# A change to a kernel

A Trainium2 kernel in raw Bass. Each change is traced through the code before it is run; then its result is given, and at the end why.

## The inputs

The reference program's inputs, by name, type and shape:

~~~text
L0_attn_hidden_states: float32 [4, 256, 512]
L0_attn_Wq: float32 [4096, 512]
L0_attn_bq: float32 [4096]
L0_attn_Wk: float32 [1024, 512]
L0_attn_bk: float32 [1024]
L0_attn_Wv: float32 [1024, 512]
L0_attn_bv: float32 [1024]
L0_attn_Wo: float32 [512, 4096]
L0_attn_M: float32 [8, 128, 128]
L0_attn_z: float32 [8, 128]
L0_ffn_W_base: float32 [512, 512]
L0_ffn_b_base: float32 [512]
L0_ffn_W_router: float32 [8, 512]
L0_ffn_A: float32 [8, 16, 512]
L0_ffn_B: float32 [8, 512, 16]
L1_attn_in_proj_w: float32 [18560, 512]
L1_attn_conv_w: float32 [10240, 1, 4]
L1_attn_conv_b: float32 [10240]
L1_attn_dt_bias: float32 [128]
L1_attn_A_log: float32 [128]
L1_attn_D: float32 [128]
L1_attn_norm_w: float32 [8192]
L1_attn_out_proj_w: float32 [512, 8192]
L1_ffn_W_up: float32 [512, 512]
L1_ffn_gate_w: float32 [4, 512]
L1_ffn_expert_bias: float32 [4]
L1_ffn_lora_A: float32 [4, 8, 512]
L1_ffn_lora_B: float32 [4, 512, 8]
~~~

## The kernel

This version passes the check below. Parts that the changes do not touch are left out, as marked.

~~~python
import concourse.bass as bass
import numpy as np
from concourse import mybir
from contextlib import ExitStack
F32 = mybir.dt.float32
F32R = mybir.dt.float32r
ALU = mybir.AluOpType
ACT = mybir.ActivationFunctionType
AX = mybir.AxisListType
P = 128
TOKENS, DIM = 1024, 512
NT = TOKENS // P
KT = DIM // P
HALF = 512
SEQS, CHUNKS = 4, 2
LN_EPS = 1e-5
AH, AG = 8, 4
DEN_EPS = 1e-6
SH, SP_, SG = 128, 64, 8
GH = SH // SG
UH = GH // 2
CT = UH * SP_ // P
INTER = SH * SP_
CONV_TILES = 2 + 2 * CT
PROJ_TILES = 2 + 4 * CT
TAPS = 4
# ... lines 27 to 29 left out
UNITS = SG * 2
UNIT = 2 * NT * UH + SEQS * UH
STEPS = 2 * NT
ORDER = [14, 10, 11, 15, 12, 13, 16, 17, 6, 0, 1, 7, 2, 3, 4, 5, 8, 9]
LEAD = 8
W_BUFS, WO_BUFS, ROW_BUFS = 3, CT, 4
# ... lines 36 to 40 left out
def mixer_kernel(nc, x_in, wq, bq, wo, mt, z, ffn0, ffn1, w_in, w_dt, par, dt_bias, a_log, w_out, out):
    sems = []
    with ExitStack() as ctx:
# ... lines 44 to 48 left out
        units_dram = nc.dram_tensor("units", (UNITS, P, UNIT), F32, kind="Internal").ap()
        bank = ctx.enter_context(nc.psum_tensor("bank", [P, 8, HALF], F32))
# ... lines 51 to 55 left out
        xdt = sb("xdt", [P, 2, UH * SP_])
        ssm_norm = Norm(nc, ctx, sems, "pn", x, ident, bank, xn=xdt)
        with ExitStack() as inner:
# ... lines 59 to 63 left out
            front_block(nc, front_sems, x, xh, xl, ident, bank, x_in, wq, bq, wo, mt, z, w, ssm_norm, w_bufs, w_in, w_sems)
# ... lines 65 to 69 left out
    def __init__(self, nc, ctx, sems, tag, x, ident, bank, xn=None):
        self.x, self.ident, self.bank = x, ident, bank
        def sb(name, shape, dt=F32):
            return ctx.enter_context(nc.sbuf_tensor(f"{tag}_{name}", shape, dt))
        def sem(name):
            return taken(nc, sems, (f"{tag}_{name}"))
# ... lines 76 to 103 left out
def turn_idle(nc, bank, ident, count, spare=7):
# ... lines 105 to 110 left out
def front_block(nc, sems, x, xh, xl, ident, bank, x_in, wq, bq, wo, mt, z, w, next_norm, w_bufs,
                w_in, w_sems):
    with ExitStack() as ctx:
        def sb(name, shape, dt=F32):
            return ctx.enter_context(nc.sbuf_tensor("a_" + name, shape, dt))
        def sem(name):
            return taken(nc, sems, ("a_" + name))
# ... lines 118 to 128 left out
        mt_sb = sb("mt", [P, AH, P])
# ... lines 130 to 148 left out
        wa_h, wa_l, wb_h, wb_l, b_h, b_l, bias_sb = *w.a[1:], *w.base[1:], *w.b[1:], w.bias
# ... lines 150 to 209 left out
        with nc.Block() as block:
            @block.sync
            def _(sp):
# ... lines 213 to 216 left out
                with nc.allow_non_contiguous_dma("first query head's bias of each group"):
                    sp.dma_start(bq_sb[:, :], bq[:, 0:AH * AG:AG]).then_inc(small_loaded, 16)
                sp.dma_start(z_sb[:, :], z).then_inc(small_loaded, 16)
                sp.dma_start(mt_sb[:, :, :], mt).then_inc(small_loaded, 16)
# ... lines 221 to 293 left out
            def _(act):
# ... lines 295 to 317 left out
                def elu_parts(h, hf):
# ... lines 319 to 323 left out
                    nc.scalar.activation(expq[:, cols], q, ACT.Relu, bias=bq_neg[:, h:h + 1],
                                         scale=-1.0).then_inc(act_chain, 1)
                    act.wait_ge(act_chain, n_half)
                    nc.scalar.activation(expq[:, cols], expq[:, cols], ACT.Exp, scale=-1.0)
                    nc.scalar.activation(reluq[:, cols], q, ACT.Relu, bias=bq_sb[:, h:h + 1]).then_inc(q_read, 1)
# ... lines 329 to 340 left out
                for slot in range(2):
                    nc.scalar.activation(mo_h[:, slot, 0, ZC:], z_sb[:], ACT.Copy).then_inc(z_hi, 1)
# ... lines 343 to 360 left out
                def scale_out(t):
# ... lines 362 to 365 left out
                    nc.scalar.activation(scaled_slot(t), bank[:, out_bank(AH - 1, t), :], ACT.Copy,
                                         scale=rden[:, (AH - 1) % 2, t:t + 1]).then_inc(scaled, 1)
# ... lines 368 to 370 left out
                def exponential(hf):
                    tiles = slice(hf * HT, (hf + 1) * HT)
                    act.wait_ge(logits_ready, hf + 1)
                    nc.scalar.activation(sel[:, 0, tiles, :], sel[:, 0, tiles, :], ACT.Exp).then_inc(probs_ready, 1)
# ... lines 375 to 414 left out
            def _(dve):
# ... lines 416 to 433 left out
                def scale(n, hf):
# ... lines 435 to 448 left out
                for hf in range(2):
                    statistics(hf)
                    scale(n, hf)
# ... lines 452 to 483 left out
                for i in range(1, AH + 2):
                    for t in range(NT):
                        if t in (1, 3) and i <= AH:
                            form_s(i - 1, t // 2)
                        if t == 4 and i == 1:
                            for slot in range(2):
                                dve.wait_ge(z_hi, slot + 1)
                                nc.vector.tensor_tensor(mo_l[:, slot, 0, ZC:], z_sb[:], f(mo_h[:, slot, 0, ZC:]),
# ... lines 492 to 509 left out
                def over(v):
                    return v.unsqueeze(2).to_broadcast([P, HT, E_N])
                def choose(hf):
# ... lines 513 to 516 left out
                    ranks = rank_of[:].unsqueeze(1).to_broadcast([P, HT, E_N])
# ... lines 518 to 543 left out
                    for t in range(hf * HT, (hf + 1) * HT):
                        nc.vector.tensor_tensor(hw[:, t, :].rearrange("p (e r) -> p e r", e=E_N),
                                                hl[:, t, 0:ER].rearrange("p (e r) -> p e r", e=E_N),
                                                sel[:, 1, t, :].unsqueeze(2).to_broadcast([P, E_N, E_RANK]),
# ... lines 548 to 565 left out
                scale(en, 0)
# ... lines 567 to 575 left out
                scale(en, 1)
# ... lines 577 to 591 left out
                scale(next_norm, 0)
# ... lines 593 to 604 left out
            def _(pe):
# ... lines 606 to 636 left out
                def out(h, t):
                    slot, tok, first = h % 2, slice(t * P, (t + 1) * P), out_bank(h, t)
                    high, low = sh[:, slot, tok], sl[:, slot, tok]
                    if h >= FUSED:
                        last = three_pass(nc, bank[:, first, :], high, low, mo_h[:, slot, :, 0:ZC],
                                          mo_l[:, slot, :, 0:ZC], True, True)
                    else:
                        three_pass(nc, bank[:, first, 0:ZC + AH], high, low, mo_h[:, slot, 0, :], mo_l[:, slot, 0, :],
                                   True, True)
                        last = three_pass(nc, bank[:, first + 1, 0:ZC], high, low, mo_h[:, slot, 1, 0:ZC],
                                          mo_l[:, slot, 1, 0:ZC], True, True)
                    last.then_inc(out_done, 1)
                pe.wait_ge(ident_ready, 1)
                for hf in range(2):
# ... lines 651 to 653 left out
                    for i in range(2):
# ... lines 655 to 659 left out
                        elif hf == 1:
# ... lines 661 to 714 left out
                def base(t):
# ... lines 716 to 719 left out
                    elif t < HT:
# ... lines 721 to 784 left out
class ExpertWeights:
    def __init__(self, nc, ctx, sems, tag, w_base, w_a, w_router, w_b, bias, experts, rank):
        self.nc, self.sources = nc, (w_base, w_a, w_router, w_b, bias)
# ... lines 788 to 793 left out
        self.bias = sb("bias", [P, bias.shape[-1]])
# ... lines 795 to 800 left out
    def load(self, sp):
        w_base, w_a, w_router, w_b, bias = self.sources
# ... lines 803 to 807 left out
        sp.dma_start(self.bias[:], bias.to_broadcast([P, bias.shape[-1]])).then_inc(self.loaded, 16)
# ... lines 809 to 820 left out
        last = three_pass(nc, bank[:, 2 * (j % 2) + hf, :], w_h[:, j % 2, k, :], w_l[:, j % 2, k, :],
                          xh[:, k, cols], xl[:, k, cols], k == 0, k == KT - 1)
    return last
def ssm_block(nc, ctx, sems, cleared, w_sems, n, x_saved, ident, bank, acc, xh, xl, xdt, w_bufs, w_in, w_dt, par, dt_bias, a_log, w_out,
# ... lines 825 to 827 left out
    def sem(name):
        return taken(nc, sems, ("m_" + name))
    CW = UH * P
    XW = UH * SP_
# ... lines 832 to 837 left out
    cb = sb("cb", [P, NT, P])
    cb_across = sb("cb_across", [P, SEQS, P])
    mt = sb("mt", [P, ROW_BUFS, UH, P])
# ... lines 841 to 859 left out
    packed = acc[:].rearrange("p t d -> p (t d)")[:, 0:UNITS * UNIT].rearrange("p (u c) -> p u c", u=UNITS)
    bias = sb("bias", [P, 1])
# ... lines 862 to 887 left out
    turned_a = mt[0:AE, 0, :, :].rearrange("p h l -> p (h l)").rearrange("p (a c) -> p a c", a=2)
    hw = mt[:, 1, :, :].rearrange("p h l -> p (h l)")[:, 0:NT * 3 * ER].rearrange("p (t c) -> p t c", t=NT)
# ... lines 890 to 921 left out
    packed_ready = sem("packed_ready")
# ... lines 923 to 929 left out
    pool_built = sem("pool_built")
    conv_par_ready = sem("conv_par_ready")
    dn_par_ready = sem("dn_par_ready")
    w_loaded, w_hi, w_split = w_sems
    wo_loaded = [sem(f"wo_loaded{i}") for i in range(WO_BUFS)]
    wo_hi = sem("wo_hi")
    wo_split = sem("wo_split")
    rows_loaded = [sem(f"rows_loaded{i}") for i in range(ROW_BUFS)]
    e_loaded = [sem(f"e_loaded{i}") for i in range(2)]
    unit_loaded = [sem(f"unit_loaded{i}") for i in range(2)]
    load_begun = sem("load_begun")
    proj_done = sem("proj_done")
    first_tap = sem("first_tap")
    conv_done = sem("conv_done")
    silu_done = sem("silu_done")
    gate_done = sem("gate_done")
    clamped = sem("clamped")
    decay_ready = sem("decay_ready")
    mt_ready = sem("mt_ready")
    cb_first_done = sem("cb_first_done")
    cb_last_done = sem("cb_last_done")
    cb_ready = sem("cb_ready")
    cb_across_done = sem("cb_across_done")
    cb_across_ready = sem("cb_across_ready")
    x_turned = sem("x_turned")
    xdt_ready = sem("xdt_ready")
    xdd_ready = sem("xdd_ready")
    diag_done = sem("diag_done")
    off_done = sem("off_done")
    off_ready = sem("off_ready")
    dx_added = sem("dx_added")
    y_ready = sem("y_ready")
    sq_ready = sem("sq_ready")
# ... lines 963 to 969 left out
    acc_added = sem("acc_added")
# ... lines 971 to 1004 left out
    TILES = PROJ_TILES
    is_conv = [j < 2 + CT or 2 + 2 * CT <= j < 2 + 3 * CT for j in ORDER]
    conv_index = {n: sum(is_conv[:n]) for n in range(TILES) if is_conv[n]}
    gate_index = {n: n - sum(is_conv[:n]) for n in range(TILES) if not is_conv[n]}
# ... lines 1009 to 1015 left out
    def at(g, s):
        return g * STEPS + (s + 1 + STEPS)
    def pair(g, s):
        return g * (STEPS // 2) + (s // 2 + 1 + STEPS // 2)
    def tile_at(g, m):
        return g * TILES + (m + 1 + TILES)
    def conv_at(g, m):
        return g * CONVS + ((m // TILES) * CONVS + conv_index[m % TILES] + 1 + CONVS)
    def gate_at(g, m):
        return g * GATES + ((m // TILES) * GATES + gate_index[m % TILES] + 1 + GATES)
    def wo_at(g, half, k):
        return g * (2 * CT) + (half * CT + k + 1)
    def own(kind):
        return kind != "lead"
# ... lines 1030 to 1033 left out
    def paired(kind, s):
        return not (kind == "last" and s >= NT)
    def masked_in(kind, s):
        if not own(kind):
            return []
        if paired(kind, s):
            return [s - 1, s] if s % 2 == 1 else []
        return [s]
    def made_in(kind, s):
        if not own(kind):
            return []
        if not paired(kind, s):
            return [s]
        return [s - 1] if behind(kind, s - 1) else []
    def made_last(kind, s):
        return kind == "last" and s == NT - 1
    def sum_bank(g, s):
        return 2 if g == LAST and s == STEPS - 1 else 7
    def across_bank(kind, s):
        return 7 if paired(kind, s) else 5
    def normal(g, s):
        return g + s // STEPS, s % STEPS
    def has_tile(kind, m):
        return kind != "last" if m >= LEAD else kind != "lead"
    def place(m):
        j = ORDER[m % TILES]
        if j < 2:
            return gate[:, 0, 2 + j, :]
        half, j = (0, j - 2) if j < 2 + 2 * CT else (1, j - 2 - 2 * CT)
        return xc[:, half, j, :] if j < CT else gate[:, half, j - CT, :]
    def conv_par(m):
        j = ORDER[m % TILES]
        return (j if j < 2 + CT else j - CT) * (TAPS + 1)
    def both(m):
        return bank[:, 2 * (m % 2):2 * (m % 2) + 2, :]
    def spread(values):
        return values.unsqueeze(2).to_broadcast([P, UH, SP_])
    LAST = SG - 1
# ... lines 1072 to 1077 left out
        return (6, 7, 1, 3)[t - HT]
    def norm_x(t):
        return (xdt[:, 0, :], xdt[:, 1, :], xdd[:], zg[:].rearrange("p c l -> p (c l)"))[t - HT]
    def run(step, prepare):
        for s in range(NT, STEPS):
            prepare(s)
            step(-1, s, "lead")
        for g in range(SG):
            kind = "first" if g == 0 else "last" if g == SG - 1 else "middle"
            for s in range(STEPS):
                step(g, s, kind)
    with nc.Block() as block:
        @block.sync
        def _(sp):
            sp.wait_ge(cleared, 1)
            sp.dma_start(dt_raw, w_dt.rearrange("p k h -> p (k h)")).then_inc(dt_loaded, 16)
            for counted in (clamped, decay_ready, mt_ready, x_turned, xdt_ready, diag_done, y_ready, sq_ready,
                            sq_summed, z_ready, zh_ready, zl_ready, out_done, acc_added):
                sp.sem_inc(counted, STEPS)
            for counted in (xdd_ready, off_done, off_ready):
                sp.sem_inc(counted, STEPS // 2)
            for counted in (first_tap, conv_done, silu_done):
                sp.sem_inc(counted, LEAD_CONVS)
            sp.sem_inc(gate_done, LEAD_GATES)
            sp.sem_inc(proj_done, LEAD)
            def load_tile(g, m):
                n = m % TILES
                src = w_in[g + (m // TILES + (1 if n >= LEAD else 0)), ORDER[n]]
                sp.dma_start(w_raw[:, m % W_BUFS, :, :], src).then_inc(w_loaded[m % W_BUFS], 16)
            def load_rows(g, s):
                g, s = g + s // STEPS, s % STEPS
                src = ncs_units[g, s // NT, s % NT].rearrange("h s -> (h s)")
                sp.dma_start(mt[:, s % ROW_BUFS, :, :].rearrange("p h s -> p (h s)"),
                             src.unsqueeze(0).to_broadcast([P, CW])).then_inc(rows_loaded[s % ROW_BUFS], 16)
            def load_e(g, s):
                g, s = g + s // STEPS, s % STEPS
                b, slot = s % NT // CHUNKS, s // 2 % 2
                for part in range(2):
                    sp.dma_start(e[part * SP_:(part + 1) * SP_, slot, :, :],
                                 ecs_units[g, s // NT, part, :, b].unsqueeze(0).to_broadcast([SP_, CT, P])
                                 ).then_inc(e_loaded[slot], 16)
# ... lines 1119 to 1122 left out
            def load_experts():
                sp.wait_ge(z_ready, at(LAST, NT - 1))
                sp.wait_ge(w_split, tile_at(LAST, LEAD - 1))
# ... lines 1126 to 1130 left out
                sp.dma_start(bias_sb, e_bias.to_broadcast([P, E_N])).then_inc(ew_loaded, 16)
            def load_residual():
                sp.wait_ge(x_stored, 16)
                sp.wait_ge(z_ready, at(LAST, NT - 1))
# ... lines 1135 to 1137 left out
            sp.dma_start(bias[:], dt_bias).then_inc(bias_loaded, 16)
# ... lines 1139 to 1146 left out
            def prepare(s):
# ... lines 1148 to 1151 left out
                if s == 13:
                    sp.wait_ge(ncs_stored, 16)
                    for row in range(ROW_BUFS):
                        load_rows(0, row)
                if s == 14:
                    sp.wait_ge(exps_ready, 1)
                    sp.dma_start(ecs_dram, ecs[:].rearrange("p a b -> p (a b)")).then_inc(ecs_stored, 16)
                    sp.wait_ge(packed_ready, 3)
                    sp.dma_start(units_dram.rearrange("u p c -> p u c"), packed).then_inc(units_stored, 16)
# ... lines 1161 to 1164 left out
            def step(g, s, kind):
# ... lines 1166 to 1168 left out
                if kind == "last" and s == NT + ROW_BUFS:
                    load_residual()
                if own(kind) and t == 2 and (half == 0 or kind != "last"):
# ... lines 1172 to 1174 left out
                for done in masked_in(kind, s):
                    if ahead(kind, done + ROW_BUFS):
                        sp.wait_ge(diag_done, at(g, done))
                        load_rows(g, done + ROW_BUFS)
# ... lines 1179 to 1183 left out
                for made in made_in(kind, s) + ([s] if made_last(kind, s) else []):
                    if made % 2 == 1 and ahead(kind, made + 4):
                        sp.wait_ge(y_ready, at(g, made))
                        load_e(g, made + 4)
                if own(kind) and t == 3 and (half == 0 or kind != "last"):
                    sp.wait_ge(xdt_ready, at(g, NT * half))
# ... lines 1190 to 1196 left out
        def _(pool):
# ... lines 1198 to 1213 left out
            def to_chunk_end(g, s):
                g, s = g + s // STEPS, s % STEPS
                half, t = divmod(s, NT)
                pool.wait_ge(xdt_ready, at(g, s))
                pool.wait_ge(unit_loaded[half], (g + 1) * 16)
                pool.wait_ge(off_done, pair(g, s - 2))
                first = 2 * NT * UH + t // CHUNKS * UH
                nc.gpsimd.tensor_tensor(xdd[:].rearrange("p (h c) -> p h c", h=UH),
                                        xdt[:, s % 2, :].rearrange("p (h c) -> p h c", h=UH),
                                        spread(unit[:, half, first:first + UH]), ALU.mult).then_inc(xdd_ready, 1)
            def split_and_square(g, s):
# ... lines 1225 to 1229 left out
                pool.wait_ge(sq_ready, at(g, s))
# ... lines 1231 to 1235 left out
            def step(g, s, kind):
# ... lines 1237 to 1248 left out
                if kind == "last" and s == NT:
                    pool.wait_ge(z_ready, at(LAST, NT - 1))
                    pool.wait_ge(w_split, tile_at(LAST, LEAD - 1))
# ... lines 1252 to 1273 left out
            pool.wait_ge(sq_summed, at(LAST, STEPS - 1))
# ... lines 1275 to 1278 left out
        def _(act):
            def w_high(g, m):
                act.wait_ge(w_loaded[m % W_BUFS], (g * (TILES // W_BUFS) + (m // W_BUFS + 5)) * 16)
                nc.scalar.activation(w_h[:, m % 2, :, :], w_raw[:, m % W_BUFS, :, :], ACT.Copy).then_inc(w_hi, 1)
            def evict(g, m):
                act.wait_ge(proj_done, tile_at(g, m))
                n = m % TILES
                src, dst = both(m).rearrange("p a c -> p (a c)"), place(m)
                free = NT - 1 if n >= LEAD else -1
                if is_conv[n]:
                    act.wait_ge(conv_par_ready, g + (2 if n >= LEAD else 1))
                    act.wait_ge(z_ready if ORDER[n] < 2 else y_ready, at(g, free))
                    w = conv_par(m)
                    nc.scalar.activation(dst, src, ACT.Identity, bias=par_conv[:, w + TAPS:w + TAPS + 1],
                                         scale=par_conv[:, w + TAPS - 1:w + TAPS]).then_inc(first_tap, 1)
                else:
                    if ORDER[n] in (8, 9):
                        act.wait_ge(cb_last_done, g + m // TILES + 2)
                        act.wait_ge(cb_across_done, g + m // TILES + 2)
                    else:
                        act.wait_ge(z_ready, at(g, free))
                    nc.scalar.activation(dst, src, ACT.Silu).then_inc(gate_done, 1)
            def silu(g, m):
                act.wait_ge(conv_done, conv_at(g, m))
                nc.scalar.activation(place(m), place(m), ACT.Silu).then_inc(silu_done, 1)
            def decay(g, s):
                g, s = g + s // STEPS, s % STEPS
                half, t = divmod(s, NT)
                act.wait_ge(rows_loaded[s % ROW_BUFS], (g * (STEPS // ROW_BUFS) + (s // ROW_BUFS + 1)) * 16)
                act.wait_ge(unit_loaded[half], (g + 1) * 16)
                for h in range(UH):
                    own_row = unit[:, half, NT * UH + t * UH + h:NT * UH + t * UH + h + 1]
                    last = nc.scalar.activation(mt[:, s % ROW_BUFS, h, :], mt[:, s % ROW_BUFS, h, :], ACT.Relu,
                                                bias=own_row)
                last.then_inc(clamped, 1)
                act.wait_ge(clamped, at(g, s))
                slot = mt[:, s % ROW_BUFS, :, :]
                nc.scalar.activation(slot, slot, ACT.Exp, scale=-1.0).then_inc(decay_ready, 1)
            def wo_high(g, half, k):
                act.wait_ge(wo_loaded[k % WO_BUFS], (g * (2 * CT // WO_BUFS) + ((half * CT + k) // WO_BUFS + 1)) * 16)
                act.wait_ge(out_done, at(g, half * NT - 1))
                act.wait_ge(dn_par_ready, g + 1)
                nw = 2 * CT + half * CT + k
                nc.scalar.activation(wo_h[:, k, :], wo_raw[:, k % WO_BUFS, :], ACT.Identity,
                                     scale=par_dn[:, nw:nw + 1]).then_inc(wo_hi, 1)
            tiles = slice(HT, NT)
            act.wait_ge(cleared, 1)
            act.wait_ge(n.var_ready, 2)
            nc.scalar.activation(n.small[:, 1, tiles], n.small[:, 0, tiles], ACT.Sqrt).then_inc(n.sd_ready, 1)
            act.wait_ge(dt_loaded, 16)
            nc.scalar.activation(dt_h, dt_raw.rearrange("p (k h) -> p k h", k=KT), ACT.Copy).then_inc(dt_hi, 1)
            for t in range(HT, NT):
                act.wait_ge(n.turned, t + 1)
                nc.scalar.activation(xh[:, :, t * P:(t + 1) * P],
                                     bank[:, norm_bank(t), :].rearrange("p (k c) -> p k c", k=KT),
                                     ACT.Copy).then_inc(n.hi_ready, 1)
            def prepare(s):
                if s == NT:
                    act.wait_ge(bias_loaded, 32)
                    nc.scalar.activation(a_pos[:], alog[:], ACT.Exp).then_inc(a_ready, 1)
                    for hf in range(2):
                        cols = slice(hf * HALF, (hf + 1) * HALF)
                        act.wait_ge(dt_mm, hf + 1)
                        nc.scalar.activation(abs_exp[:, cols], bank[:, 4 + hf, :], ACT.Abs,
                                             bias=bias[:, 0:1]).then_inc(abs_ready, 1)
                        act.wait_ge(abs_ready, hf + 1)
                        nc.scalar.activation(abs_exp[:, cols], abs_exp[:, cols], ACT.Exp, scale=-1.0).then_inc(e_ready, 1)
                        nc.scalar.activation(positive[:, cols], bank[:, 4 + hf, :], ACT.Relu,
                                             bias=bias[:, 0:1]).then_inc(positive_ready, 1)
                if s == 13:
                    act.wait_ge(ncs_ready, 1)
                    v = ncs.rearrange("p (b c s) -> p b c s", b=SEQS, c=CHUNKS)
                    nc.scalar.activation(ecs[:], v[:, :, 1, :], ACT.Exp, scale=-1.0)
                    for b in range(SEQS):
                        last = nc.scalar.activation(end[:, b, :], v[:, b, 0, :], ACT.Exp, bias=neg_last[:, b:b + 1])
                    last.then_inc(exps_ready, 1)
            def square_and_high(g, s):
                act.wait_ge(y_ready, at(g, s))
                act.wait_ge(sq_summed, at(g, s - 1))
                nc.scalar.activation(ysq[:], y[:], ACT.Square).then_inc(sq_ready, 1)
# ... lines 1359 to 1361 left out
            def step(g, s, kind):
                half, t = divmod(s, NT)
                for m in EARLY[s]:
                    if has_tile(kind, m) and not (kind == "last" and s == NT):
# ... lines 1366 to 1368 left out
                if kind == "lead" and s == NT + 2:
# ... lines 1370 to 1372 left out
                    nc.scalar.activation(series, square, ACT.Copy, scale=1.0 / 13.0).then_inc(square_ready, 1)
                if own(kind) and t == 1:
                    for k in range(CT):
                        wo_high(g, half, k)
                    if paired(kind, s):
# ... lines 1378 to 1382 left out
                if s == STEPS - 1 and kind != "last":
                    act.wait_ge(cb_across_done, g + 2)
                    act.wait_ge(off_done, pair(g, s))
# ... lines 1386 to 1389 left out
                if paired(kind, s) and t != 1:
                    for made in made_in(kind, s):
                        square_and_high(g, made)
                for m in EARLY[s]:
                    if has_tile(kind, m) and is_conv[m % TILES]:
# ... lines 1395 to 1402 left out
                if not paired(kind, s):
# ... lines 1404 to 1408 left out
                if kind == "last" and s == NT + 1:
                    act.wait_ge(ew_loaded, 112)
                    act.wait_ge(proj_done, tile_at(LAST, LEAD - 1))
# ... lines 1412 to 1417 left out
                if kind == "last" and s == STEPS - 2:
                    act.wait_ge(crs_ready, 1)
                    for t in (2, 3):
                        nc.scalar.activation(acc[:, t, :], acc[:, t, :], ACT.Identity,
                                             scale=csmall[:, 5, t:t + 1]).then_inc(scaled, 1)
# ... lines 1423 to 1430 left out
            def high(t):
                act.wait_ge(y_ready, at(LAST, STEPS - 1))
# ... lines 1433 to 1435 left out
            def normalise_by_act(t):
                act.wait_ge(scale_ready, 1)
                act.wait_ge(xn_turned, t - HT + 1)
                nc.scalar.activation(xn[:, t % HT, :], acc[:, t, :], ACT.Identity, bias=n.small[:, 4, t:t + 1],
                                     scale=n.small[:, 5, t:t + 1]).then_inc(xn_by_act, 1)
# ... lines 1441 to 1448 left out
            def lora_high(hf):
                act.wait_ge(hw_turned, hf + 1)
                act.wait_ge(out_done, at(LAST, STEPS - 1))
# ... lines 1452 to 1473 left out
        def _(dve):
# ... lines 1475 to 1540 left out
                if s == 12:
                    dve.wait_ge(ones_ready, 1)
                    for t in range(NT):
                        cols = slice(t * P, (t + 1) * P)
                        last = nc.vector.tensor_tensor_scan(ncs[:, cols], ones_row, adt[:, cols], 0.0, ALU.mult, ALU.add)
                    link(last)
                    v = ncs.rearrange("p (b c s) -> p b c s", b=SEQS, c=CHUNKS)
                    nc.vector.tensor_scalar(neg_last[:], v[:, :, 0, P - 1], -1.0, None, ALU.mult).then_inc(ncs_ready, 1)
            def prepare_turned(s):
                if s == 13:
                    heads = NT * UH
                    dve.wait_ge(x_stored, 16)
                    dve.wait_ge(dt_turned, 1)
                    nc.vector.tensor_copy(packed[:, :, 0:heads].rearrange("p u (t h) -> p t u h", t=NT),
                                          bank[:, 4:6, :].rearrange("p a (q u h) -> p (a q) u h", u=UNITS, h=UH)
                                          ).then_inc(packed_ready, 1)
                    dve.wait_ge(rest_turned, 1)
                    nc.vector.tensor_scalar(packed[:, :, heads:2 * heads].rearrange("p u (t h) -> p t u h", t=NT),
                                            bank[:, 6:8, :].rearrange("p a (q u h) -> p (a q) u h", u=UNITS, h=UH),
                                            -1.0, None, ALU.mult).then_inc(packed_ready, 1)
                if s == 14:
                    heads = NT * UH
                    dve.wait_ge(end_turned, 1)
                    nc.vector.tensor_copy(packed[:, :, 2 * heads:].rearrange("p u (b h) -> p b u h", b=SEQS),
                                          bank[:, 4, :].rearrange("p (b u h) -> p b u h", u=UNITS, h=UH)
                                          ).then_inc(packed_ready, 1)
                    dve.wait_ge(packed_ready, 3)
                    nc.vector.tensor_copy(unit[:, 0, :], packed[:, 0, :]).then_inc(unit_loaded[0], 16)
                    dve.wait_ge(unit_loaded[0], 16)
            def prepare(s):
                prepare_dt(s)
                prepare_turned(s)
            def taps(g, m):
                dve.wait_ge(first_tap, conv_at(g, m))
                src = both(m).rearrange("p a (b l) -> p (a b) l", b=2)
                dst = place(m).rearrange("p (b l) -> p b l", b=SEQS)
                length = TOKENS // SEQS
# ... lines 1578 to 1586 left out
            def add_out(g, s):
                dve.wait_ge(out_done, at(g, s))
                dve.wait_ge(acc_zeroed, 1)
                nc.vector.tensor_tensor(acc[:, s % NT, :], acc[:, s % NT, :], bank[:, sum_bank(g, s), :],
                                        ALU.add).then_inc(acc_added, 1)
            def times_dt(g, s):
# ... lines 1593 to 1595 left out
                dve.wait_ge(x_turned, at(g, s))
                dve.wait_ge(diag_done, at(g, s - 2))
                if s % 2 == 0:
                    dve.wait_ge(xdd_ready, pair(g, s - 2))
                nc.vector.tensor_tensor(xdt[:, s % 2, :].rearrange("p (h c) -> p h c", h=UH),
                                        bank[:, 6, :].rearrange("p (h c) -> p h c", h=UH),
                                        spread(unit[:, half, t * UH:(t + 1) * UH]), ALU.mult).then_inc(xdt_ready, 1)
            def wo_low(g, half, k):
                dve.wait_ge(wo_hi, wo_at(g, half, k))
                nw = 2 * CT + half * CT + k
                nc.vector.scalar_tensor_tensor(out=wo_l[:, k, :], in0=wo_raw[:, k % WO_BUFS, :],
                                               scalar=par_dn[:, nw:nw + 1], in1=f(wo_h[:, k, :]),
                                               op0=ALU.mult, op1=ALU.subtract).then_inc(wo_split, 1)
            def cb_evict(part):
                nc.vector.tensor_tensor(cb[:, part * CT:(part + 1) * CT, :],
                                        bank[:, 5 - part, :].rearrange("p (b c) -> p b c", c=P),
                                        causal[:].unsqueeze(1).to_broadcast([P, CT, P]),
                                        ALU.mult).then_inc(cb_ready, 1)
            def mask(g, s):
                g, s = g + s // STEPS, s % STEPS
                dve.wait_ge(decay_ready, at(g, s))
                dve.wait_ge(cb_ready, g * 2 + (1 if s < CT else 2))
                slot = mt[:, s % ROW_BUFS, :, :]
                nc.vector.tensor_tensor(slot, slot, cb[:, s % NT, :].unsqueeze(1).to_broadcast([P, UH, P]),
                                        ALU.mult).then_inc(mt_ready, 1)
            def scale_across(g, s, kind):
                dve.wait_ge(off_done, pair(g, s))
                dve.wait_ge(e_loaded[s // 2 % 2], (g * 4 + (s // 4 + 1)) * 32)
                off = e[:, s // 2 % 2, :, :]
                nc.vector.tensor_tensor(off, bank[:, across_bank(kind, s), :].rearrange("p (c l) -> p c l", c=CT), off,
                                        ALU.mult).then_inc(off_ready, 1)
            def make_y(g, s):
                g, s = normal(g, s)
                half, t = divmod(s, NT)
                by_tensor = g == LAST and half == 1
                from_bank = 4 if by_tensor else 4 + s % 2
                off = e[:, s // 2 % 2, :, :]
                dve.wait_ge(diag_done, at(g, s))
                dve.wait_ge(ecs_stored, 16)
                dve.wait_ge(sq_ready, at(g, s - 1))
                dve.wait_ge(z_ready, at(g, s - 1))
# ... lines 1637 to 1644 left out
                if by_tensor and s % 2 == 1:
                    dve.wait_ge(off_ready, pair(g, s))
                    last = nc.vector.tensor_tensor(y[:], whole, off, ALU.add)
                elif s % 2 == 1:
                    last.then_inc(dx_added, 1)
                    dve.wait_ge(dx_added, g * (STEPS // 2) + (s // 2 + 1))
                    dve.wait_ge(off_ready, pair(g, s))
                    last = nc.vector.tensor_tensor(y[:], y[:], off, ALU.add)
                last.then_inc(y_ready, 1)
            def make_z(g, s):
                g, s = normal(g, s)
                half, t = divmod(s, NT)
                dve.wait_ge(y_ready, at(g, s))
                dve.wait_ge(zl_ready, at(g, s - 1))
                if t == 0:
                    dve.wait_ge(gate_done, gate_at(g, half * LEAD - 1))
                nc.vector.tensor_tensor(zg[:], y[:], gate[:, half, :, t * P:(t + 1) * P],
                                        ALU.mult).then_inc(z_ready, 1)
            def step(g, s, kind):
# ... lines 1664 to 1666 left out
                if kind == "last" and s == STEPS - 3:
                    variance_of_sums(0)
                if kind == "last" and s == STEPS - 1:
                    combine(0)
                    combine(1)
                if s == NT and kind in ("first", "middle"):
                    copy_conv_par(g + 1)
                if s == NT - 1 and kind == "last":
                    dve.wait_ge(w_split, tile_at(LAST, LEAD - 1))
                    for ct in range(CT):
                        nc.vector.tensor_scalar(d_mat[:, ct, :], ident[:], par_dn[:, CT + ct:CT + ct + 1], None,
                                                ALU.mult).then_inc(d_ready, 1)
                if paired(kind, s):
                    for made in made_in(kind, s):
                        make_y(g, made)
                        make_z(g, made)
                    if own(kind) and s % 2 == 1:
                        scale_across(g, s, kind)
                if ahead(kind, s + 1) and s != STEPS - 1:
                    times_dt(g, s + 1)
                if kind == "last" and s == STEPS - 3:
                    dve.wait_ge(ew_hi, 3)
                    for k in (2, 3):
                        nc.vector.tensor_tensor(wb_l[:, k, :], wb_raw[:, k, :], f(wb_h[:, k, :]),
                                                ALU.subtract).then_inc(base_lo, 1)
                if s == 0 and own(kind):
                    if g > 0:
                        dve.wait_ge(y_ready, at(g, -1))
                    nc.vector.tensor_copy(par_dn[:], par_all[:, bass.ds(g, 1), CONV_PAR:PAR].rearrange(
                        "p a b -> p (a b)")).then_inc(dn_par_ready, 1)
                    dve.wait_ge(dn_par_ready, g + 1)
                if own(kind) and t == 1:
                    for k in range(CT):
                        wo_low(g, half, k)
                for m in EARLY[s]:
                    if has_tile(kind, m) and is_conv[m % TILES]:
                        taps(g, m)
                if s == STEPS - 2 and kind != "last":
                    dve.wait_ge(cb_first_done, g + 2)
                    cb_evict(0)
                    dve.wait_ge(cb_last_done, g + 2)
                    cb_evict(1)
                if not paired(kind, s):
                    for made in made_in(kind, s):
                        if made % 2 == 1 and made == s:
                            scale_across(g, made, kind)
                        make_y(g, made)
                        make_z(g, made)
                if kind == "lead" and s == STEPS - 1:
                    times_dt(g, s + 1)
                if ahead(kind, s + 2):
                    mask(g, s + 2)
                if made_last(kind, s):
# ... lines 1720 to 1730 left out
            def variance_of_sums(hf):
                tiles = slice(hf * HT, (hf + 1) * HT)
                dve.wait_ge(ssum_done, hf + 1)
                dve.wait_ge(w_split, tile_at(LAST, LEAD - 1))
                nc.vector.tensor_scalar(csmall[:, 0, tiles], bank[:, 3, tiles], 1.0 / INTER, SSM_EPS,
                                        ALU.mult, ALU.add).then_inc(cvar_ready, 1)
            def sums_to_scale(hf):
                tiles = slice(hf * HT, (hf + 1) * HT)
                if hf == 0:
                    part = bank[:, 0, 0:3 * HT].rearrange("p (i t) -> p i t", i=3)
                    dve.wait_ge(gate_done, gate_at(LAST, LEAD - 1))
# ... lines 1742 to 1773 left out
            def combine(t):
                dve.wait_ge(xs_loaded[t // HT], 16)
                dve.wait_ge(acc_added, at(LAST, NT + t))
                nc.vector.scalar_tensor_tensor(out=acc[:, t, :], in0=acc[:, t, :], scalar=csmall[:, 5, t:t + 1],
                                               in1=xs[:, t, :], op0=ALU.mult, op1=ALU.add).then_inc(combined, 1)
            def choose(hf):
                tiles = slice(hf * HT, (hf + 1) * HT)
                ranks = rank_of.unsqueeze(1).to_broadcast([P, HT, E_N])
# ... lines 1782 to 1785 left out
                link(nc.vector.tensor_tensor(p, hl[:, tiles, ER:ER + E_N],
                                             bias_sb.unsqueeze(1).to_broadcast([P, HT, E_N]), ALU.add))
                link(nc.vector.tensor_reduce(best[:, 0, tiles], p, AX.X, ALU.max))
                link(nc.vector.tensor_tensor(marked, p, best[:, 0, tiles].unsqueeze(2).to_broadcast([P, HT, E_N]),
# ... lines 1790 to 1792 left out
                link(nc.vector.tensor_tensor(onehot, ranks, best[:, 1, tiles].unsqueeze(2).to_broadcast([P, HT, E_N]),
                                             ALU.is_equal))
                for t in range(hf * HT, (hf + 1) * HT):
                    nc.vector.tensor_tensor(
                        hw[:, t, :].rearrange("p (i e r) -> p i e r", i=3, e=E_N),
                        hl[:, t, 0:ER].rearrange("p (e r) -> p e r", e=E_N).unsqueeze(1).to_broadcast(
                            [P, 3, E_N, E_RANK]),
                        sel[:, 2, t, :].unsqueeze(2).to_broadcast([P, E_N, E_RANK]).unsqueeze(1).to_broadcast(
# ... lines 1801 to 1813 left out
            add_out(LAST, STEPS - 2)
# ... lines 1815 to 1819 left out
            add_out(LAST, STEPS - 1)
# ... lines 1821 to 1840 left out
            add_experts(0)
            low(5)
            low(6)
            low(7)
            add_experts(1)
            add_experts(2)
            add_experts(3)
            choose(1)
            lora_low(1)
            for t in range(HT, NT):
                add_experts(t)
        @block.tensor
        def _(pe):
            def project(g, m, hf):
                if hf == 0:
                    pe.wait_ge(w_split, tile_at(g, m))
                    before = m - 2
                    if is_conv[before % TILES]:
                        pe.wait_ge(conv_done, conv_at(g, before))
                    else:
                        pe.wait_ge(gate_done, gate_at(g, before))
                last = project_half(nc, bank, w_h, w_l, xh, xl, m, hf)
                if hf == 1:
                    last.then_inc(proj_done, 1)
            def turn(g, s):
                g, s = g + s // STEPS, s % STEPS
                half, t = divmod(s, NT)
                if t == 0:
                    pe.wait_ge(silu_done, conv_at(g - 1 + half, X_LAST[half]))
                pe.wait_ge(xdt_ready, at(g, s - 1))
                for ct in range(CT):
                    last = nc.tensor.transpose(bank[:, 6, ct * P:(ct + 1) * P], xc[:, half, ct, t * P:(t + 1) * P],
                                               ident[:])
                last.then_inc(x_turned, 1)
            def diag(g, s):
                pe.wait_ge(mt_ready, at(g, s))
                pe.wait_ge(xdt_ready, at(g, s))
                by_tensor = g == LAST and s >= NT
                to_bank = 4 if by_tensor else 4 + s % 2
                if s == STEPS - 2 and not by_tensor:
                    pe.wait_ge(cb_ready, g * 2 + 4)
                pe.wait_ge(y_ready, at(g, s - 1 if by_tensor and s > NT else s - 2))
                for h in range(UH):
                    row = (h % 2) * SP_
                    last = nc.tensor.matmul(bank[row:row + SP_, to_bank, (h // 2) * P:(h // 2 + 1) * P],
                                            xdt[:, s % 2, h * SP_:(h + 1) * SP_], mt[:, s % ROW_BUFS, h, :],
                                            start=h < 2 or not by_tensor, stop=not by_tensor)
                if by_tensor:
                    half, t = divmod(s, NT)
                    pe.wait_ge(d_ready, CT)
                    for ct in range(CT):
                        last = nc.tensor.matmul(bank[:, 4, ct * P:(ct + 1) * P], d_mat[:, ct, :],
                                                xc[:, half, ct, t * P:(t + 1) * P], start=False, stop=ct == CT - 1)
                last.then_inc(diag_done, 1)
            def across(g, s, kind):
                pe.wait_ge(cb_across_ready, g + 1)
                pe.wait_ge(xdd_ready, pair(g, s))
                pe.wait_ge(off_ready, pair(g, s - 2))
                if paired(kind, s):
                    pe.wait_ge(acc_added, at(g, s - 2))
                else:
                    pe.wait_ge(y_ready, at(g, NT - 1))
                for ct in range(CT):
                    last = nc.tensor.matmul(bank[:, across_bank(kind, s), ct * P:(ct + 1) * P], xdd[:, ct * P:(ct + 1) * P],
                                            cb_across[:, s % NT // CHUNKS, :], start=True, stop=True)
                last.then_inc(off_done, 1)
            def add_up(g, s):
                g, s = g + s // STEPS, s % STEPS
                half, t = divmod(s, NT)
                pe.wait_ge(zh_ready, at(g, s))
                pe.wait_ge(acc_added, at(g, s - (2 if g == LAST and s == STEPS - 1 else 1)))
                if s % 2 == 0 and not (g == LAST and s >= NT):
                    pe.wait_ge(off_ready, pair(g, s + 1))
                for ct in range(CT):
                    if t == 0:
                        pe.wait_ge(wo_split, wo_at(g, half, ct))
                    nc.tensor.matmul(bank[:, sum_bank(g, s), :], z_h[:, s % 2, ct, :], wo_h[:, ct, :], start=ct == 0, stop=False)
                    nc.tensor.matmul(bank[:, sum_bank(g, s), :], z_h[:, s % 2, ct, :], wo_l[:, ct, :], start=False, stop=False)
                pe.wait_ge(zl_ready, at(g, s))
                for ct in range(CT):
                    last = nc.tensor.matmul(bank[:, sum_bank(g, s), :], z_l[:, s % 2, ct, :], wo_h[:, ct, :], start=False,
                                            stop=ct == CT - 1)
                last.then_inc(out_done, 1)
            def dt_half(hf):
                cols = slice(hf * HALF, (hf + 1) * HALF)
                for k in range(KT):
                    last = three_pass(nc, bank[:, 4 + hf, :], dt_h[:, k, :], dt_l[:, k, :], xh[:, k, cols], xl[:, k, cols],
                                      k == 0, k == KT - 1)
                return last
# ... lines 1930 to 1941 left out
            def prepare(s):
# ... lines 1943 to 1957 left out
                if s == 14:
                    pe.wait_ge(exps_ready, 1)
                    pe.wait_ge(packed_ready, 2)
                    for b in range(SEQS):
                        last = nc.tensor.transpose(bank[:, 4, b * P:(b + 1) * P], end[:, b, :], ident[:])
                    last.then_inc(end_turned, 1)
            def within(part):
                for i in range(CT):
                    cols = slice((part * CT + i) * P, (part * CT + i + 1) * P)
                    last = nc.tensor.matmul(bank[:, 5 - part, i * P:(i + 1) * P], b_cm[:, cols], c_cm[:, cols],
                                            start=True, stop=True)
                return last
            def step(g, s, kind):
                if ahead(kind, s + 1) and s != STEPS - 1:
                    turn(g, s + 1)
                for ready in masked_in(kind, s):
                    diag(g, ready)
                if own(kind) and s % 2 == 1:
                    across(g, s, kind)
                todo = [m for m in PROJECTED[s] if has_tile(kind, m)]
                for m in todo[:1]:
                    if own(kind) or m >= LEAD + 2:
                        project(g, m, 0)
                    if s == STEPS - 2 and kind != "last":
                        pe.wait_ge(silu_done, conv_at(g, C_TILE))
                        if own(kind):
                            pe.wait_ge(y_ready, at(g, s - 1))
                        else:
                            pe.wait_ge(packed_ready, 3)
                        within(0).then_inc(cb_first_done, 1)
                        within(1).then_inc(cb_last_done, 1)
                        pe.wait_ge(xdt_ready, at(g, s + 1))
                        for b in range(SEQS):
                            first = b * CHUNKS * P
                            last = nc.tensor.matmul(bank[:, 6, b * P:(b + 1) * P], b_cm[:, first:first + P],
                                                    c_cm[:, first + P:first + 2 * P], start=True, stop=True)
                        last.then_inc(cb_across_done, 1)
                    project(g, m, 1)
                if s == STEPS - 1 and kind != "last":
                    pe.wait_ge(cb_across_ready, g + 2)
                    turn(g, s + 1)
                if behind(kind, s - 1):
                    add_up(g, s - 1)
                if kind == "last" and s == STEPS - 4:
                    sums(0)
                if s != STEPS - 1:
                    for m in todo[1:]:
                        project(g, m, 0)
                        project(g, m, 1)
            def sums(hf):
                pe.wait_ge(sq_summed, at(LAST, NT + (hf + 1) * HT - 1))
                pe.wait_ge(gate_done, gate_at(LAST, LEAD - 1))
# ... lines 2010 to 2013 left out
            def turn_norm(t):
# ... lines 2015 to 2018 left out
                if t == 2:
                    pe.wait_ge(y_ready, at(LAST, STEPS - 1))
                if t == 3:
                    pe.wait_ge(off_ready, pair(LAST, STEPS - 1))
# ... lines 2023 to 2049 left out
            def base(t, ks=range(KT)):
# ... lines 2051 to 2054 left out
                if t == 1:
                    pe.wait_ge(acc_added, at(LAST, STEPS - 1))
# ... lines 2057 to 2073 left out
            add_up(LAST, STEPS - 1)
# ... lines 2075 to 2103 left out
def _experts(w_base, a, router, b, bias):
    e, r, d = a.shape
    return [_by_contraction(w_base), _by_contraction(a.reshape(e * r, d)), _by_contraction(router),
            np.ascontiguousarray(b.transpose(0, 2, 1).reshape(e * r, -1)), bias.reshape(1, -1)]
def _layout(i):
# ... lines 2109 to 2130 left out
    for tag, parts in (("f0", _experts(i["L0_ffn_W_base"], i["L0_ffn_A"], i["L0_ffn_W_router"], i["L0_ffn_B"],
# ... lines 2132 to 2134 left out
        for name, a in zip(("base", "a", "router", "b", "bias"), parts):
            arrays[f"{tag}_{name}"] = a
    return {k: np.ascontiguousarray(v) for k, v in arrays.items()}
def kernel(**inputs):
# ... lines 2139 to 2144 left out
    ffn = [[t[f"{tag}_{n}"] for n in ("base", "a", "router", "b", "bias")] for tag in ("f0", "f1")]
# ... lines 2146 to 2149 left out
~~~

## The check

Each version is built for the chip and then run in the instruction-level simulator with its race detector on. The run must end, and the outputs must be finite and agree with the reference within bounds. A version can fail by a data race, a semaphore race, a deadlock, NaN or inf, wrong values, a read of memory that it has not written, or a refusal by the build. The simulator fills memory that was never written with NaN and refuses most reads of bytes that still belong to an earlier tile.

## Change 1, to the kernel above

~~~diff
--- before.py
+++ after.py
@@ -943,7 +943,6 @@
     conv_done = sem("conv_done")
     silu_done = sem("silu_done")
     gate_done = sem("gate_done")
-    clamped = sem("clamped")
     decay_ready = sem("decay_ready")
     mt_ready = sem("mt_ready")
     cb_first_done = sem("cb_first_done")
@@ -1091,7 +1090,7 @@
         def _(sp):
             sp.wait_ge(cleared, 1)
             sp.dma_start(dt_raw, w_dt.rearrange("p k h -> p (k h)")).then_inc(dt_loaded, 16)
-            for counted in (clamped, decay_ready, mt_ready, x_turned, xdt_ready, diag_done, y_ready, sq_ready,
+            for counted in (decay_ready, mt_ready, x_turned, xdt_ready, diag_done, y_ready, sq_ready,
                             sq_summed, z_ready, zh_ready, zl_ready, out_done, acc_added):
                 sp.sem_inc(counted, STEPS)
             for counted in (xdd_ready, off_done, off_ready):
@@ -1308,12 +1307,9 @@
                 act.wait_ge(unit_loaded[half], (g + 1) * 16)
                 for h in range(UH):
                     own_row = unit[:, half, NT * UH + t * UH + h:NT * UH + t * UH + h + 1]
-                    last = nc.scalar.activation(mt[:, s % ROW_BUFS, h, :], mt[:, s % ROW_BUFS, h, :], ACT.Relu,
-                                                bias=own_row)
-                last.then_inc(clamped, 1)
-                act.wait_ge(clamped, at(g, s))
-                slot = mt[:, s % ROW_BUFS, :, :]
-                nc.scalar.activation(slot, slot, ACT.Exp, scale=-1.0).then_inc(decay_ready, 1)
+                    last = nc.scalar.activation(mt[:, s % ROW_BUFS, h, :], mt[:, s % ROW_BUFS, h, :], ACT.Exp,
+                                                bias=own_row, scale=-1.0)
+                last.then_inc(decay_ready, 1)
             def wo_high(g, half, k):
                 act.wait_ge(wo_loaded[k % WO_BUFS], (g * (2 * CT // WO_BUFS) + ((half * CT + k) // WO_BUFS + 1)) * 16)
                 act.wait_ge(out_done, at(g, half * NT - 1))
@@ -1555,9 +1551,9 @@
                                           bank[:, 4:6, :].rearrange("p a (q u h) -> p (a q) u h", u=UNITS, h=UH)
                                           ).then_inc(packed_ready, 1)
                     dve.wait_ge(rest_turned, 1)
-                    nc.vector.tensor_scalar(packed[:, :, heads:2 * heads].rearrange("p u (t h) -> p t u h", t=NT),
-                                            bank[:, 6:8, :].rearrange("p a (q u h) -> p (a q) u h", u=UNITS, h=UH),
-                                            -1.0, None, ALU.mult).then_inc(packed_ready, 1)
+                    nc.vector.tensor_copy(packed[:, :, heads:2 * heads].rearrange("p u (t h) -> p t u h", t=NT),
+                                          bank[:, 6:8, :].rearrange("p a (q u h) -> p (a q) u h", u=UNITS, h=UH)
+                                          ).then_inc(packed_ready, 1)
                 if s == 14:
                     heads = NT * UH
                     dve.wait_ge(end_turned, 1)
@@ -1616,8 +1612,9 @@
                 dve.wait_ge(decay_ready, at(g, s))
                 dve.wait_ge(cb_ready, g * 2 + (1 if s < CT else 2))
                 slot = mt[:, s % ROW_BUFS, :, :]
-                nc.vector.tensor_tensor(slot, slot, cb[:, s % NT, :].unsqueeze(1).to_broadcast([P, UH, P]),
-                                        ALU.mult).then_inc(mt_ready, 1)
+                nc.vector.scalar_tensor_tensor(out=slot, in0=slot, scalar=1.0,
+                                               in1=cb[:, s % NT, :].unsqueeze(1).to_broadcast([P, UH, P]),
+                                               op0=ALU.min, op1=ALU.mult).then_inc(mt_ready, 1)
             def scale_across(g, s, kind):
                 dve.wait_ge(off_done, pair(g, s))
                 dve.wait_ge(e_loaded[s // 2 % 2], (g * 4 + (s // 4 + 1)) * 32)
~~~

### Trace

1. The diff, hunk by hunk.
- Semaphore `clamped` is no longer taken.
- `clamped` leaves the list that `sp` raises by `STEPS` (16).
- `decay`: UH Relu activations plus one Exp over a slot of `mt` become UH Exp activations with `scale=-1.0, bias=own_row`; the last raises `decay_ready`. The wait on `clamped` goes.
- `prepare_turned(13)`: the copy of PSUM banks 6 and 7 into `packed[:, :, heads:2*heads]` loses its factor -1.0.
- `mask`: `tensor_tensor` mult becomes `scalar_tensor_tensor`, min with 1.0, then mult with `cb`; buffers `mt`, `cb`; semaphore `mt_ready`.

2. Sizes. `GH = SH // SG` = 64/8... corrected here: `SH` is 128, so GH = 16, UH = 8, CT = 8*64/128 = 4, NT = 8, STEPS = 16, UNITS = 16, UNIT = 2*8*8 + 4*8 = 160. `heads` = 64, so the altered columns of `packed` are 64 to 127, and the `unit` columns that `decay` takes are `NT*UH + t*UH + h`: 64 at t=0, h=0 up to 127 at t=7, h=7. The two ranges match exactly.

3. Is the algebra the same? Before: bias was -c_own, the row held c_row, Relu gave max(c_row - c_own, 0), and Exp with scale -1 gave exp(-max(c_row - c_own, 0)). After: the activation computes func(scale*in + bias) = exp(-c_row + c_own), with the bias now positive because the negation is gone. Then min with 1 gives exp(min(c_own - c_row, 0)), the same value. The sign change and the scale change fit together.

4. Does another reader need the negated columns? Printed readers of `unit` are `times_dt` (columns `t*UH`, below 64), `to_chunk_end` (columns from `2*NT*UH` = 128), and `decay` (64 to 127). The copy of `packed` to `unit[:, 0, :]` and the store to `units_dram` move them untouched. The Pool engine's full body and lines 1139 to 1146 are left out; among printed lines only `decay` uses columns 64 to 127.

5. Is the ordering of `packed` kept? The new `tensor_copy` raises `packed_ready` by 1 as before, after `dve.wait_ge(rest_turned, 1)`; the total stays 3: two at step 13 and one at step 14. `pe.wait_ge(packed_ready, 2)` and `sp.wait_ge(packed_ready, 3)` remain satisfiable. The copy reads PSUM on the Vector engine with a four-byte type, one PSUM input, SBUF output. The preceding statement is a `tensor_copy` of the same form from banks 4 and 5, with the same rearranges, so the shapes [P, 8, 16, 8] agree.

6. The removed wait. `act.wait_ge(clamped, at(g, s))` ordered the in-place Relu writes before the Exp read on the same engine. Now each of the eight activations reads and writes its own [P, 128] slice, h = 0 to 7, once. No activation reads bytes that another of the eight wrote, so that dependency has vanished. No DMA, PSUM or cross-engine edge rested on `clamped` in the printed lines; its other mentions are all in the diff.

7. Does `decay_ready` cover all eight slices? Only the h=7 activation increments. The Trainium skill states that the Scalar engine's queue is strict FIFO, though issue order alone says nothing about h=0's completion. The former `clamped` increment sat on the eighth Relu in the same way and the Exp over the whole slot relied on it, so the detector accepted a last-of-eight increment as covering the earlier seven on this engine. The new consumer is on another engine, where the same completion count is what `mask` takes: `dve.wait_ge(decay_ready, at(g, s))`. The `expq` of the end factors does the like: `last.then_inc(exps_ready, 1)` after four `end` writes and the `ecs` write, read by PE. That is a cross-engine instance among printed lines.

8. Counts of `decay_ready`. `sp` raises it by 16, then one per slot. s=0, g=0: at = 0 + 0 + 17 = 17. Middle g=3, s=5: 48 + 22 = 70. Last g=7, s=15: 112 + 32 = 144 = 16 + 128. One increment per `decay` call, as before, so no wait changes.

9. Slot reuse. `load_rows(g, done + ROW_BUFS)` waits on `diag_done`, which follows `mt_ready`, which follows `mask`, which follows `decay_ready`. For s=0 the slot is 0, reloaded for s=4 only after `diag` at 0. `rows_loaded` still waits (s//4+1)*16: s=0 gives 16, s=4 gives 32 on slot 0. This chain does not involve `clamped`.

10. Is the new Vector instruction legal? `in0` and `out` are [P, 8, 128] in SBUF; `in1` is `cb[:, s % 8, :]` broadcast with a zero step over h, as the former second operand. Both inputs are fp32 tensors starting at partition 0, so the different-quadrant hang does not arise. The scalar is an immediate. `wo_low` uses the same call with `op0=ALU.mult`; `min` is a compare op of the same ALU. Output onto `in0` has exact overlap, in step, as the old in-place product had.

11. Can the exponent overflow? Exponent c_own - c_row is positive for non-causal pairs (row earlier than own). c is a scan over 128 tokens of `adt`, restarted per tile. `ecs` takes exp(-c), so c grows upward. At row 0 and own 127 the exponent is the sum of 127 terms of dt times a. Above about 88.7 fp32 gives +inf in `mt`. Then min(inf, 1) = 1 and 1 * cb, with `causal` zeroing that entry: 0. No NaN follows, since the min precedes the product. The values of `a_log` and `dt_bias` are not printed, so whether inf occurs is open. If it does, it lives only between `decay` and `mask`. Whether the check objects to an inf inside a buffer is not settled by the printed lines, which name outputs as required finite.

12. Causal entries. There c_own - c_row is at most 0, so exp is at most 1 and the min leaves it; on the diagonal the difference is 0, and any result slightly above 1 is clipped. Rounding differs from before only by the fused add, far below the bounds. No stale use of the old sign shows in `mask` or `diag`.

13. Weighing. Ordering, counts, columns and signs all close; no deadlock or race appears. The riskiest new access is the Exp without a clamp over `mt`, whose large or infinite non-causal entries are closed by `op0=ALU.min` with 1.0 before the multiply. The remaining risk is an objection to inf on the way, which depends on unseen input magnitudes; the forecast is a pass, with E as the alternative.

Verdict before the run: it passes the check (chance of passing: 60 in 100).

### Result

The version produced NaN or inf.

~~~text
NonfiniteError: dt.float32@m_mt_set+128:[[4096, 128], [1, 128]]_acted has 28 nonfinite elements, 0.1708984375%
~~~

## Trying a fix

Step 11 found this. `+128` with strides 4096 and 1 names `mt` slot 0, h=1; 28 of 16,384 elements is the printed percentage. The check refuses them at the Exp, so the limit must precede it; Vector can supply it, leaving the fused Scalar pass.

~~~diff
--- before.py
+++ after.py
@@ -944,4 +944,5 @@
     silu_done = sem("silu_done")
     gate_done = sem("gate_done")
+    clamped = sem("clamped")
     decay_ready = sem("decay_ready")
     mt_ready = sem("mt_ready")
@@ -1306,4 +1307,5 @@
                 act.wait_ge(rows_loaded[s % ROW_BUFS], (g * (STEPS // ROW_BUFS) + (s // ROW_BUFS + 1)) * 16)
                 act.wait_ge(unit_loaded[half], (g + 1) * 16)
+                act.wait_ge(clamped, g * STEPS + s + 1)
                 for h in range(UH):
                     own_row = unit[:, half, NT * UH + t * UH + h:NT * UH + t * UH + h + 1]
@@ -1608,4 +1610,13 @@
                                         causal[:].unsqueeze(1).to_broadcast([P, CT, P]),
                                         ALU.mult).then_inc(cb_ready, 1)
+            def clamp(g, s):
+                g, s = g + s // STEPS, s % STEPS
+                half, t = divmod(s, NT)
+                dve.wait_ge(rows_loaded[s % ROW_BUFS], (g * (STEPS // ROW_BUFS) + (s // ROW_BUFS + 1)) * 16)
+                dve.wait_ge(unit_loaded[half], (g + 1) * 16)
+                slot = mt[:, s % ROW_BUFS, :, :]
+                first = NT * UH + t * UH
+                nc.vector.tensor_tensor(slot, slot, unit[:, half, first:first + UH].unsqueeze(2).to_broadcast([P, UH, P]),
+                                        ALU.max).then_inc(clamped, 1)
             def mask(g, s):
                 g, s = g + s // STEPS, s % STEPS
@@ -1659,4 +1670,6 @@
                                         ALU.mult).then_inc(z_ready, 1)
             def step(g, s, kind):
+                if ahead(kind, s + 2):
+                    clamp(g, s + 2)
                 half, t = divmod(s, NT)
                 if behind(kind, s - 2):
~~~

With each row raised to at least `own_row`, the exponent is at most zero before Exp, and causal entries keep their values. `clamped` starts at zero and rises once per slot, so the count is `g * STEPS + s + 1`. The new risk is a deadlock: the calls of `decay` are left out and likely run two steps ahead, like `mask`. The clamp at the top of the Vector step should precede them, so a pass is likelier than not. Chance of passing: 72 in 100.

The patched version passed the check.

The run confirms that bounding the rows before `ACT.Exp` cures the fault, and that the new hand-off ends without deadlock or race; the patched version was not run on a chip. The clamp's place rests on a guess, marked "likely", at the left-out calls of `decay`. It gives up the removal of `clamped`, and Exp now waits for Vector. By the arithmetic `op0=ALU.min` has become needless. Scalar's former Relu was another place.

## Why change 1 failed

An activation's result is tested where it is made, so a nonfinite value ends the run even if a later instruction would remove it; the rule comes from the message. Before the change, Relu of c_row - c_own ran first, so the exponent was never above 0. After it, a non-causal entry has the exponent c_own - c_row, which can be above 0, and where it is too large for fp32 the Exp gives inf.

By the arithmetic a chip would probably be unharmed, since min(inf, 1) is 1 and `causal` zeroes that entry. That was not run. If it holds, the patch removes the inf that the check refuses and changes no output.

The trace in hindsight. Step 11 reached the right place and left it open: "Whether the check objects to an inf inside a buffer is not settled by the printed lines". The check lists "NaN or inf" among the failures, separately from the demand on outputs. It does not say in which buffer, so the message settled the question. Step 13 then closed it wrongly with `op0=ALU.min`, which runs on another engine after the activation has written its result. The patched version keeps that min but no longer relies on it against overflow.

The magnitudes of `adt` are indeed not printed, but the removed `ACT.Relu` before `ACT.Exp` was a printed sign that the exponent needed bounding first.

Step 7 calls the `exps_ready` instance "The `expq` of the end factors"; the printed buffers are `ecs` and `end`, and `expq` belongs to `front_block`. Its point about one increment on the last of several instructions is unaffected. Step 12 expects a rounding difference from the fused add. The Trainium skill's page "ScalarE: Activation LUTs" gives scale and bias one rounding together, and the negations are exact, so a causal entry's exponent is rounded as before. Steps 2 and 8 recount correctly.

To carry over. When a clamp is moved from before an exponential to after it, show that the exponential stays finite over every element computed, masked ones included, or bound its exponent first. A later min or mask does not help where the checker tests each activation's own output.
